# A change to a kernel

A Trainium2 kernel in Tile for eight cores. Each change is traced through the code before it is run; then its result is given, and at the end why.

## The inputs

From the reference program:

~~~python
kernel_name = 'mk_hybrid_d1_jaxref_r8_1bcb6a'
~~~

The reference program's inputs, by name, type and shape, before any split over the cores:

~~~text
L0_attn_a_hidden_states: bfloat16 [4, 512, 256]
L0_attn_a_Wq: bfloat16 [256, 256]
L0_attn_a_bq: bfloat16 [256]
L0_attn_a_Wk: bfloat16 [256, 256]
L0_attn_a_bk: bfloat16 [256]
L0_attn_a_Wv: bfloat16 [256, 256]
L0_attn_a_bv: bfloat16 [256]
L0_attn_a_Wo: bfloat16 [256, 256]
L0_attn_a_bo: bfloat16 [256]
L0_attn_a_latent_keys: bfloat16 [64, 256]
L0_attn_b_Wq: bfloat16 [256, 256]
L0_attn_b_Wk: bfloat16 [256, 256]
L0_attn_b_Wv: bfloat16 [256, 256]
L0_attn_b_Wo: bfloat16 [256, 256]
L0_attn_b_Wg1: bfloat16 [8, 256]
L0_attn_b_Wg2: bfloat16 [256, 8]
L0_attn_b_o_norm_weight: bfloat16 [8]
L0_ffn_Wsh_up: bfloat16 [2, 256, 128]
L0_ffn_Wsh_down: bfloat16 [2, 128, 256]
L0_ffn_Wrt_up: bfloat16 [16, 256, 128]
L0_ffn_Wrt_down: bfloat16 [16, 128, 256]
L0_ffn_W_router: bfloat16 [256, 16]
~~~

## The kernel

This version passes the check below. Lines that stand in the diff are not repeated here, as marked.

~~~python
import math
import numpy as np
import ml_dtypes
import concourse.bass as bass
from concourse import mybir
from concourse.replica_groups import get_cc_xor_peer_info
F32 = mybir.dt.float32
BF16 = mybir.dt.bfloat16
F16 = mybir.dt.float16
ALU = mybir.AluOpType
ACTF = mybir.ActivationFunctionType
AX = mybir.AxisListType
BIG = 1e30
MASK16 = 60000.0
N_EXP = 16
PTW = 768
OFF_A, OFF_B = 64, 576
Q_LO = (0, 64, 128, 192)
def input_shard_spec():
# ... lines 20 to 49 stand in the diff
    tri = np.where(np.arange(64)[None, :] >= (r % 64)[:, None], 3.0e38, 0.0)
    ind = (r[:, None] // 32 == np.arange(4)[None, :]) / 32.0
    m8 = (r[:, None] // 16 == np.arange(8)[None, :]) * 1.0
    m16 = (r[:, None] // 8 == np.arange(16)[None, :]) * 1.0
    kc = np.zeros((128, 4, 24), np.float32)
    for b in range(4):
        kc[r, b, 4 * b + r // 32] = -MASK16
        kc[:, b, 16] = 256.0
    e0 = np.zeros((128, 128), np.float32)
    e0[0] = 1.0
    rsc = np.where((r % 32 >= 8) & (r % 32 < 24), MASK16, 1.0).astype(np.float32)[:, None]
    t16 = np.concatenate([ident, ind, kc.reshape(128, 96), e0], 1).astype(np.float16)
    tb = np.concatenate([ident, tri, m8, m16], 1).astype(ml_dtypes.bfloat16)
    return t16, tb, rsc
def kernel(tc, ins, outs):
    from contextlib import ExitStack
    nc = tc.nc
    with ExitStack() as es:
        _body(tc, nc, ins, outs[0], es)
def _body(tc, nc, ins, out, es):
    V, S, G, T = nc.vector, nc.scalar, nc.gpsimd, nc.tensor
    W = {k.replace("L0_", ""): v for k, v in ins.items()}
    cpool = es.enter_context(tc.sbuf_pool(name="const", bufs=1))
    wpool = es.enter_context(tc.sbuf_pool(name="work", bufs=2))
    spool = es.enter_context(tc.sbuf_pool(name="small", bufs=4))
# ... lines 75 to 80 stand in the diff
        return psum.tile(shape, dt, tag="ps", name=name)
    prep_n = [0]
    def ps2(shape, dt=F32, name="psp"):
        prep_n[0] ^= 1
        return pacc.tile(shape, dt, tag=f"acc{prep_n[0]}", name=name)
    xown = ct([128, 2, 256], F16, name="xown")
    xpar = ct([128, 2, 256], F16, name="xpar")
    xkv = ct([128, 2, 4, 2, 64], F16, name="xkv")
    gath = ct([128, 2, 8, 256], name="gath")
    par = nc.sync.snap(nc.sync.partition_id() % 2)
    xin = ct([128, 2, 256], name="xin")
    xsrc = W["attn_a_hidden_states"][0].rearrange("(t i q s) d -> q t i s d", t=2, i=4, q=2, s=32)
    for t in range(2):
        nc.sync.dma_start(
            out=xin[:, t, :],
# ... lines 96 to 109 stand in the diff
    kconst = t16[:, 132:228].rearrange("p (b c) -> p b c", b=4)
    e0 = t16[:, 228:356]
    def load2(name, eng):
        t = ct([128, 2, 256], name="w_" + name)
        eng.dma_start(out=t[:], in_=W[name].rearrange("(t p) f -> p t f", p=128))
        return t
    nc.scalar.dma_start(out=tb[:], in_=tb_d[:])
    nc.scalar.dma_start(out=lat[:], in_=W["attn_a_latent_keys"][:, :])
    wq_a = load2("attn_a_Wq", nc.scalar)
    nc.scalar.dma_start(out=t16[:], in_=t16_d[:])
# ... lines 120 to 126 stand in the diff
    wr = ct([128, 2, 16], name="wr")
    nc.sync.dma_start(out=wr[:], in_=W["ffn_W_router"].rearrange("(p k) e -> p k e", k=2))
    wup = ct([128, 18, 2, 128], name="wup")
    wdn = ct([128, 18, 256], name="wdn")
    nc.sync.dma_start(out=wup[:, 0:2], in_=W["ffn_Wsh_up"].rearrange("e (p k) d -> p e k d", k=2))
    nc.sync.dma_start(out=wdn[:, 0:2], in_=W["ffn_Wsh_down"].rearrange("e p h -> p e h"))
    wq_b = load2("attn_b_Wq", nc.sync)
    wk_b = load2("attn_b_Wk", nc.sync)
    wv_b = load2("attn_b_Wv", nc.sync)
    wo_b = load2("attn_b_Wo", nc.sync)
    wg1 = ct([8, 256], name="wg1")
    nc.sync.dma_start(out=wg1[:], in_=W["attn_b_Wg1"][:, :])
    wg2 = ct([128, 2, 8], name="wg2")
    nc.sync.dma_start(out=wg2[:], in_=W["attn_b_Wg2"].rearrange("(t p) r -> p t r", p=128))
    for q in range(2):
        sl = slice(8 * q, 8 * q + 8)
# ... lines 143 to 187 stand in the diff
    latT = ct([128, 2, 64], name="latT")
# ... lines 189 to 195 stand in the diff
            op=ALU.mult,
# ... lines 197 to 238 stand in the diff
            T.matmul(pcm[:, k], lhsT=kslice(wv_a[:, j], k), rhs=woTa[:, j], start=(j == 0), stop=(j == 1))
    S.copy(out=cmat[:], in_=pcm[:])
# ... lines 241 to 346 stand in the diff
            pb = ps([128, 2, 256])
            for u in range(2):
                T.matmul(pb[:, u], lhsT=sel[:, 2 * i + u - 2], rhs=gT[:], start=True, stop=True)
            mid2 = cpool.tile([128, 2, 256], BF16, tag=f"mid2_{i}", name=f"mid2_{i}")
            V.tensor_tensor(out=mid2[:], in0=mids[i][:], in1=pb[:], op=ALU.mult)
            mids[i] = mid2
        def down(i, t):
# ... lines 354 to 384 stand in the diff
        inc0 = bin(peer.peer_dma_mask).count("1")
        cc.remote_dma(
            xpar[:].rearrange("p k t -> p (k t)"), xown[:].rearrange("p k t -> p (k t)"),
            remote_sem=cc.sems[0], pid=peer.peer_pid, routing_id=peer.peer_routing_id, dma_engine_mask=peer.peer_dma_mask,
        )
    cc.wait_inc(cc.sems[0], inc0, acquire=[xpar[:]])
# ... lines 391 to 476 stand in the diff
        sa = {(v, u): ps([128, 448], name="sa") for v in range(2) for u in range(2)}
        sb = [ps([128, 2, 192], name="sb") for u in range(2)]
        def mm(dst, v, u, k0, q0):
            T.matmul(dst, lhsT=KT[rr[u], g + v, k0:k0 + 128], rhs=QT[rr[u], g + v, q0:256], start=True, stop=True)
        for v in range(2):
            for u in range(2):
                mm(sa[v, u][:, 192:448], v, u, 0, 0)
            for u in range(2):
                mm(sa[v, u][:, 0:192], v, u, 128, 64)
            for u in range(2):
                S.activation(PT[:, 4 * (g + v) + j + u, 64:512], sa[v, u][:], ACTF.Exp)
        for v in range(2):
            for u in range(2):
                mm(sb[u][:, v, 64:192], v, u, 256, 128)
            for u in range(2):
                mm(sb[u][:, v, 0:64], v, u, 384, 192)
        for u in range(2):
            h0 = 4 * g + j + u
            hs = slice(h0, h0 + 5, 4)
            S.activation(PT[:, hs, 576:768], sb[u][:], ACTF.Exp)
            w1 = PT[0:64, hs, 64:448].rearrange("p h (a c) -> p h a c", a=2)[:, :, :, 0:64]
            w2 = PT[0:64, hs, 576:704].rearrange("p h (a c) -> p h a c", a=2)
            for w in (w1, w2):
                V.tensor_tensor(
                    out=w, in0=w, in1=tri[0:64].unsqueeze(1).unsqueeze(1).to_broadcast([64, 2, 2, 64]), op=ALU.min
                )
    def pv(p):
        g, j = 2 * (p // 2), 2 * (p % 2)
        for h in (4 * g + j, 4 * g + j + 1, 4 * g + j + 4, 4 * g + j + 5):
            for t, o, b, st, sp in (
                (0, 0, 1, True, False), (0, 256, 0, False, True),
                (1, 128, 1, True, False), (1, 384, 0, False, False), (1, 512, 3, False, False), (1, 640, 2, False, True),
            ):
# ... lines 510 to 551 stand in the diff
        for arm in tc.SwitchCoreId([mybir.EngineType.Pool], n=256):
            me = arm.logical % 8
            if me:
                peer = get_cc_xor_peer_info(arm.logical, me, node_id_4=arm.node_id_4)
                cc.remote_dma(
                    gath[:, t, me], x4[:, t],
                    remote_sem=cc.sems[1 + t], pid=peer.peer_pid, routing_id=peer.peer_routing_id,
                    dma_engine_mask=peer.peer_dma_mask,
                )
            else:
                n = 0
                for r in range(1, 8):
# ... lines 564 to 570 stand in the diff
        for r in range(1, 8):
            (nc.sync if r % 2 else nc.scalar).dma_start(out=ov[r // 2, r % 2, t], in_=gath[:, t, r])
~~~

## The check

Each version is built for the chip and then run in the instruction-level simulator with its race detector on. The run must end, and the outputs must be finite and agree with the reference within bounds. A version can fail by a data race, a semaphore race, a deadlock, NaN or inf, wrong values, a read of memory that it has not written, or a refusal by the build. The simulator fills memory that was never written with NaN and refuses most reads of bytes that still belong to an earlier tile. Tile gives a tile its slot at its first write; tiles of one tag take their slots in the order in which the code first writes them, while other ready work may be reordered; a deadlock over slots is found when the kernel is built.

## Change 1, to the kernel above

~~~diff
--- before.py
+++ after.py
@@ -20,30 +20,26 @@
     return {"L0_attn_a_hidden_states": (("core_a", "core_b"), None, None)}
 def _parity_tables():
     inv = 1.0 / 10000.0 ** (np.arange(0, 8, 2, dtype=np.float32) / np.float32(8))
-    out = np.zeros((2, 128, 128), np.float32)
+    fut = np.zeros((2, 128, 32), np.float32)
+    rot = np.zeros((2, 128, 6, 16), np.float32)
     r = np.arange(128)
+    def cs(chunk):
+        pos = (chunk * 32 + r % 32).astype(np.float32)
+        f = pos[:, None] * inv[None, :].astype(np.float32)
+        c, s = np.cos(f), np.sin(f)
+        return np.concatenate([c, c, -s, s], 1)
     for p in range(2):
         for t in range(2):
             chunk = 2 * (4 * t + r // 32) + p
-            pos = (chunk * 32 + r % 32).astype(np.float32)
-            f = pos[:, None] * inv[None, :].astype(np.float32)
-            c, s = np.cos(f), np.sin(f)
-            sc = np.float32(1.0 / math.sqrt(8))
-            out[p, :, 32 + t * 8:32 + t * 8 + 8] = np.concatenate([c, c], 1) * sc
-            out[p, :, 48 + t * 8:48 + t * 8 + 8] = np.concatenate([-s, s], 1) * sc
+            rot[p, :, t] = cs(chunk) * np.float32(1.0 / math.sqrt(8))
             for n in range(16):
                 b, w = n // 4, n % 4
                 kc = 2 * (2 * b + w % 2) + (p if w < 2 else 1 - p)
-                out[p, :, t * 16 + n] = np.where(kc == chunk, BIG, np.where(kc > chunk, -BIG, 0.0))
+                fut[p, :, t * 16 + n] = np.where(kc == chunk, BIG, np.where(kc > chunk, -BIG, 0.0))
         for b in range(4):
             w = r // 32
-            kc = 2 * (2 * b + w % 2) + np.where(w < 2, p, 1 - p)
-            pos = (kc * 32 + r % 32).astype(np.float32)
-            f = pos[:, None] * inv[None, :].astype(np.float32)
-            c, s = np.cos(f), np.sin(f)
-            out[p, :, 64 + b * 8:64 + b * 8 + 8] = np.concatenate([c, c], 1)
-            out[p, :, 96 + b * 8:96 + b * 8 + 8] = np.concatenate([-s, s], 1)
-    return out
+            rot[p, :, 2 + b] = cs(2 * (2 * b + w % 2) + np.where(w < 2, p, 1 - p))
+    return fut, rot.reshape(2, 128, 96).astype(np.float16)
 def _const_tables():
     r = np.arange(128)
     ident = np.eye(128, dtype=np.float32)
@@ -75,6 +71,7 @@
     mpool = es.enter_context(tc.sbuf_pool(name="mid", bufs=4))
     psum = es.enter_context(tc.psum_pool(name="psum", bufs=6))
     pacc = es.enter_context(tc.psum_pool(name="pacc", bufs=1))
+    ET = mybir.EngineType
     def ct(shape, dt=BF16, name=None):
         return cpool.tile(shape, dt, name=name)
     def ps(shape, dt=F32, name="ps"):
@@ -96,14 +93,17 @@
             in_=xsrc[bass.ds(par, 1), t].rearrange("q i s d -> (q i) s d"),
         )
     t16_np, tb_np, rsc_np = _const_tables()
+    fut_np, rot_np = _parity_tables()
     tb_d = nc.inline_tensor(tb_np, name="const_bf16")
     t16_d = nc.inline_tensor(t16_np, name="const_f16")
     rsc_d = nc.inline_tensor(rsc_np, name="const_f32")
-    ptab_d = nc.inline_tensor(_parity_tables(), name="parity_tables")
+    fut_d = nc.inline_tensor(fut_np, name="future_tables")
+    rot_d = nc.inline_tensor(rot_np, name="rope_tables")
     tb = ct([128, tb_np.shape[1]], name="tb")
     t16 = ct([128, t16_np.shape[1]], F16, name="t16")
     rsc = ct([128, 1], F32, name="rsc")
-    ptab = ct([128, 128], F32, name="ptab")
+    fut = ct([128, 32], F32, name="fut")
+    rot = ct([128, 96], F16, name="rot")
     lat = ct([64, 256], name="lat")
     ident, tri, m8, m16 = tb[:, 0:128], tb[:, 128:192], tb[:, 192:200], tb[:, 200:216]
     ident16, ind = t16[:, 0:128], t16[:, 128:132]
@@ -120,7 +120,7 @@
     bqv = ct([128, 2, 2], name="bqv")
     nc.scalar.dma_start(out=bqv[:, 0, :], in_=W["attn_a_bq"].rearrange("(t p) -> p t", p=128))
     wo_a = load2("attn_a_Wo", nc.scalar)
-    wv_a = load2("attn_a_Wv", nc.scalar)
+    wv_a = load2("attn_a_Wv", nc.sync)
     nc.sync.dma_start(out=bqv[:, 1, :], in_=W["attn_a_bv"].rearrange("(t p) -> p t", p=128))
     bo = ct([1, 256], name="bo")
     nc.sync.dma_start(out=bo[:], in_=W["attn_a_bo"].rearrange("(o f) -> o f", o=1))
@@ -143,45 +143,50 @@
         nc.sync.dma_start(out=wup[:, 2 + 8 * q:10 + 8 * q], in_=W["ffn_Wrt_up"][sl].rearrange("e (p k) d -> p e k d", k=2))
         nc.sync.dma_start(out=wdn[:, 2 + 8 * q:10 + 8 * q], in_=W["ffn_Wrt_down"][sl].rearrange("e p h -> p e h"))
     nc.sync.dma_start(out=rsc[:], in_=rsc_d[:])
-    nc.sync.dma_start(out=ptab[:], in_=ptab_d[bass.ds(par, 1)].rearrange("q p f -> (q p) f"))
+    nc.sync.dma_start(out=fut[:], in_=fut_d[bass.ds(par, 1)].rearrange("q p f -> (q p) f"))
+    nc.sync.dma_start(out=rot[:], in_=rot_d[bass.ds(par, 1)].rearrange("q p f -> (q p) f"))
     onorm = ct([128, 8], name="onorm")
     nc.sync.dma_start(out=onorm[:], in_=W["attn_b_o_norm_weight"][:].partition_broadcast(128))
-    V.memset(gath[:], 0.0)
+    G.memset(gath[:], 0.0)
     cc = es.enter_context(tc.collective(replica_groups=[list(range(8))], shared_outs=[xpar[:], gath[:]], sems=3))
-    mhalf = ct([128, 1], F32, name="mhalf")
+    es.enter_context(tc.manual_schedule(engines={ET.PE, ET.Activation, ET.DVE, ET.Pool}))
+    mhalf = ct([128, 16], F32, name="mhalf")
     V.memset(mhalf[:], -0.5)
-    rows = ct([128, 1280], F16, name="rows")
+    rows = ct([128, 256], F16, name="rows")
     V.memset(rows[:], 0.0)
     gpad = ct([128, 2, 128], F16, name="gpad")
     V.memset(gpad[:], 0.0)
-    Qt = ct([128, 2, 32, 32], F16, name="Qt")
-    V.memset(Qt[:], 0.0)
-    PT = ct([128, 32, PTW], name="PT")
-    V.memset(PT[:, :, 0:64], 0.0)
-    V.memset(PT[:, :, 512:576], 0.0)
     Vt = ct([128, 4, 32, 9], name="Vt")
     V.memset(Vt[:, :, :, 8:9], 1.0)
+    dummy = ct([128, 1], F32, name="dummy")
     def kslice(ap, k):
         return ap.rearrange("p (c k) -> p k c", k=2)[:, k]
-    def ln_tile(src, t, dsts):
-        st = spool.tile([128, 6], F32, name="st")
-        mv = spool.tile([128, 2], F32, name="mv")
-        V.bn_stats(out=st[:], in_=src[:, t])
-        V.bn_aggr(out=mv[:], in_=st[:])
-        rs = spool.tile([128, 1], F32, name="rs")
-        V.tensor_scalar(out=rs[:], in0=mv[:, 1:2], scalar1=1e-5, scalar2=None, op0=ALU.add)
-        G.tensor_tensor(out=rs[:], in0=rs[:], in1=mhalf[:], op=ALU.pow)
-        xn = wpool.tile([128, 256], F16, name="xn")
-        V.tensor_scalar(
-            out=xn[:], in0=src[:, t], scalar1=mv[:, 0:1], scalar2=rs[:], op0=ALU.subtract, op1=ALU.mult
-        )
-        px = ps([128, 2, 128], F16)
-        for k in range(2):
-            T.transpose(px[:, k], kslice(xn[:], k), ident16)
-        for eng, dst in dsts(px):
-            (S.copy if eng == "S" else V.tensor_copy)(out=dst[0], in_=dst[1])
     def tcols(t):
         return slice(t * 128, (t + 1) * 128)
+    class LN:
+        def __init__(self, src, t):
+            self.src, self.t = src[:, t], t
+        def stats(self):
+            st = spool.tile([128, 6], F32, name="st")
+            self.mv = spool.tile([128, 2], F32, name="mv")
+            V.bn_stats(out=st[:], in_=self.src)
+            V.bn_aggr(out=self.mv[:], in_=st[:])
+            self.rs = spool.tile([128, 1], F32, name="rs")
+            V.tensor_scalar(out=self.rs[:], in0=self.mv[:, 1:2], scalar1=1e-5, scalar2=None, op0=ALU.add)
+            G.tensor_tensor(out=self.rs[:], in0=self.rs[:], in1=mhalf[:, 0:1], op=ALU.pow)
+        def norm(self):
+            self.xn = wpool.tile([128, 256], F16, name="xn")
+            V.tensor_scalar(
+                out=self.xn[:], in0=self.src, scalar1=self.mv[:, 0:1], scalar2=self.rs[:], op0=ALU.subtract, op1=ALU.mult
+            )
+        def transpose(self):
+            self.px = ps([128, 2, 128], F16)
+            for k in range(2):
+                T.transpose(self.px[:, k], kslice(self.xn[:], k), ident16)
+        def rest(self, dst):
+            self.norm()
+            self.transpose()
+            V.tensor_copy(out=dst, in_=self.px[:])
     pt = ps([128, 2, 64], BF16)
     for j in range(2):
         T.transpose(pt[:, j], lat[:, j * 128:(j + 1) * 128], ident[0:64, 0:64])
@@ -189,7 +194,7 @@
     V.tensor_copy(out=latT[:], in_=pt[:])
     latbd = ct([128, 2, 8, 64], name="latbd")
     for j in range(2):
-        V.tensor_tensor(
+        (V, G)[j].tensor_tensor(
             out=latbd[:, j],
             in0=latT[:, j].unsqueeze(1).to_broadcast([128, 8, 64]),
             in1=m8.unsqueeze(2).to_broadcast([128, 8, 64]),
@@ -197,42 +202,101 @@
         )
     x1 = ct([128, 2, 256], F32, name="x1")
     xnT = ct([128, 2, 256], F16, name="xnT1")
-    for t in range(2):
-        ln_tile(xin, t, lambda px: [("V", (xnT[:, :, tcols(t)], px[:]))])
+    ln = [LN(xin, t) for t in range(2)]
+    ln[0].stats()
     amat = ct([128, 2, 1024], F16, name="amat")
     for j in range(2):
         for k in range(2):
             pa = ps([128, 512])
             T.matmul(pa[:], lhsT=kslice(wq_a[:, j], k), rhs=latbd[:, j], start=True, stop=True)
             S.activation(amat[:, k, j * 512:(j + 1) * 512], pa[:], ACTF.Copy, scale=0.25)
-    for j in range(2):
-        pc = ps([1, 512])
-        T.matmul(pc[:], lhsT=bqv[:, 0, j:j + 1], rhs=latbd[:, j], start=True, stop=True)
-        S.activation(rows[0:1, j * 512:(j + 1) * 512], pc[:], ACTF.Copy, scale=0.25)
-    def transpose_w(w, strided):
+    bqb = ct([128, 2, 128], name="bqb")
+    V.tensor_scalar(
+        out=bqb[:], in0=bqv[:, 0, :].unsqueeze(2).to_broadcast([128, 2, 128]), scalar1=0.25, scalar2=None, op0=ALU.mult
+    )
+    ln[0].rest(xnT[:, :, tcols(0)])
+    ln[1].stats()
+    ln[1].norm()
+    def transpose_w(w, strided, dst):
         pw = ps2([128, 2, 256], BF16)
         for a in range(2):
             for o in range(2):
                 src = kslice(w[:, o], a) if strided else w[:, o, a * 128:(a + 1) * 128]
                 T.transpose(pw[:, a, o * 128:(o + 1) * 128], src, ident)
-        return pw
-    pw = transpose_w(wo_a, False)
+        S.copy(out=dst, in_=pw[:])
+    w01 = [ct([128, 16, 64], F16, name=f"w01_{t}") for t in range(2)]
+    exs = [ct([128, 16, 64], F16, name=f"ex_{t}") for t in range(2)]
+    units = [(t, hh) for t in range(2) for hh in range(2)]
+    pls, v8s, d4s, rcs = {}, {}, {}, {}
+    def logits(t, hh):
+        pl = pls[t, hh] = ps([128, 8, 64])
+        for k in range(2):
+            T.matmul(pl[:], lhsT=xnT[:, k, tcols(t)], rhs=amat[:, k, hh * 512:(hh + 1) * 512], start=(k == 0), stop=False)
+        T.matmul(pl[:], lhsT=bqb[:, hh], rhs=latbd[:, hh], start=False, stop=True)
+    def maxes(t, hh):
+        pl = pls[t, hh]
+        v8 = v8s[t, hh] = ct([128, 8, 8], F32, name=f"v8_{t}{hh}")
+        for h in range(8):
+            V.max(out=v8[:, h], in_=pl[:, h])
+        nm = d4s[t, hh, 0] = ct([128, 8], F32, name=f"nm_{t}{hh}")
+        V.tensor_scalar(out=nm[:], in0=v8[:, :, 0], scalar1=-1.0, scalar2=None, op0=ALU.mult)
+        d4 = d4s[t, hh] = ct([128, 8, 4], F32, name=f"d4_{t}{hh}")
+        V.tensor_tensor(out=d4[:], in0=v8[:, :, 0:4], in1=v8[:, :, 0:1].to_broadcast([128, 8, 4]), op=ALU.subtract)
+        S.activation(d4[:], d4[:], ACTF.Exp)
+        for h in range(8):
+            S.activation(exs[t][:, hh * 8 + h], pl[:, h], ACTF.Exp, bias=nm[:, h:h + 1])
+    def mask(t, hh):
+        hsl = slice(hh * 8, hh * 8 + 8)
+        V.tensor_tensor(
+            out=w01[t][:, hsl], in0=pls[t, hh][:], in1=v8s[t, hh][:, :, 3:4].to_broadcast([128, 8, 64]), op=ALU.is_ge
+        )
+        s4 = spool.tile([128, 8], F32, name="s4")
+        rc = spool.tile([128, 8], F16, name="rc")
+        V.tensor_reduce(out=s4[:], in_=d4s[t, hh][:], axis=AX.X, op=ALU.add)
+        with nc.allow_low_precision("softmax weights are kept in fp16"):
+            V.reciprocal(out=rc[:], in_=s4[:])
+        V.tensor_tensor(
+            out=w01[t][:, hsl], in0=w01[t][:, hsl], in1=rc[:].unsqueeze(2).to_broadcast([128, 8, 64]), op=ALU.mult
+        )
+    def weigh(t, hh):
+        hsl = slice(hh * 8, hh * 8 + 8)
+        V.tensor_tensor(out=exs[t][:, hsl], in0=exs[t][:, hsl], in1=w01[t][:, hsl], op=ALU.mult)
+    wTs = [ct([128, 8, 128], F16, name=f"wT{t}") for t in range(2)]
+    def wtrans(t, q):
+        pq = ps([128, 4, 128], F16)
+        for u in range(4):
+            T.transpose(pq[:, u], exs[t][:, (4 * q + u) * 2:(4 * q + u) * 2 + 2, :], ident16)
+        (S.copy if q == 0 else V.tensor_copy)(out=wTs[t][:, 4 * q:4 * q + 4], in_=pq[:])
+    bmat = ct([128, 8, 256], F16, name="bmat")
+    cmat = ct([128, 2, 256], F16, name="cmat")
+    def attn_out(t):
+        po = ps([128, 256])
+        for k in range(2):
+            T.matmul(po[:], lhsT=xnT[:, k, tcols(t)], rhs=cmat[:, k], start=(k == 0), stop=False)
+        T.matmul(po[:], lhsT=e0, rhs=rows[:], start=False, stop=False)
+        for kt in range(8):
+            T.matmul(po[:], lhsT=wTs[t][:, kt], rhs=bmat[:, kt], start=False, stop=(kt == 7))
+        V.tensor_tensor(out=x1[:, t], in0=po[:], in1=xin[:, t], op=ALU.add)
+    logits(0, 0)
+    logits(0, 1)
+    ln[1].transpose()
+    V.tensor_copy(out=xnT[:, :, tcols(1)], in_=ln[1].px[:])
+    logits(1, 0)
+    logits(1, 1)
     woTa = ct([128, 2, 256], name="woTa")
-    S.copy(out=woTa[:], in_=pw[:])
-    bmat = ct([128, 8, 256], F16, name="bmat")
+    maxes(0, 0)
+    transpose_w(wo_a, False, woTa[:])
+    maxes(0, 1)
+    mask(0, 0)
     for kk in range(4):
         pb = ps2([128, 2, 256])
         for u in range(2):
             kt = 2 * kk + u
-            j = kt // 4
             T.matmul(
-                pb[:, u],
-                lhsT=latbd[:, j, (kt % 4) * 2:(kt % 4) * 2 + 2, :],
-                rhs=woTa[:, j],
+                pb[:, u], lhsT=latbd[:, kt // 4, (kt % 4) * 2:(kt % 4) * 2 + 2, :], rhs=woTa[:, kt // 4],
                 start=True, stop=True,
             )
         S.copy(out=bmat[:, 2 * kk:2 * kk + 2], in_=pb[:])
-    cmat = ct([128, 2, 256], F16, name="cmat")
     pcm = ps2([128, 2, 256])
     for k in range(2):
         for j in range(2):
@@ -241,106 +305,76 @@
     pbr = ps2([1, 256])
     for j in range(2):
         T.matmul(pbr[:], lhsT=bqv[:, 1, j:j + 1], rhs=woTa[:, j], start=(j == 0), stop=(j == 1))
-    V.tensor_tensor(out=rows[0:1, 1024:1280], in0=pbr[:], in1=bo[:], op=ALU.add)
-    w01 = [ct([128, 16, 64], F16, name=f"w01_{t}") for t in range(2)]
-    exs = [ct([128, 16, 64], F16, name=f"ex_{t}") for t in range(2)]
-    v8 = ct([128, 2, 16, 8], F32, name="v8")
-    units = [(t, hh) for t in range(2) for hh in range(2)]
-    pls = {}
-    for t, hh in units:
-        pl = ps([128, 8, 64])
-        pls[t, hh] = pl
-        for k in range(2):
-            T.matmul(pl[:], lhsT=xnT[:, k, tcols(t)], rhs=amat[:, k, hh * 512:(hh + 1) * 512], start=(k == 0), stop=False)
-        T.matmul(pl[:], lhsT=e0, rhs=rows[:, hh * 512:(hh + 1) * 512], start=False, stop=True)
-    for t, hh in units:
-        pl = pls[t, hh]
-        hsl = slice(hh * 8, hh * 8 + 8)
-        for h in range(8):
-            V.max(out=v8[:, t, hh * 8 + h], in_=pl[:, h])
-        vv = v8[:, t, hsl]
-        d4 = spool.tile([128, 8, 4], F32, name="d4")
-        s4 = spool.tile([128, 8], F32, name="s4")
-        nb = spool.tile([128, 8], F32, name="nb")
-        V.tensor_tensor(out=d4[:], in0=vv[:, :, 0:4], in1=vv[:, :, 0:1].to_broadcast([128, 8, 4]), op=ALU.subtract)
-        S.activation(d4[:], d4[:], ACTF.Exp)
-        V.tensor_reduce(out=s4[:], in_=d4[:], axis=AX.X, op=ALU.add)
-        S.activation(s4[:], s4[:], ACTF.Ln)
-        V.scalar_tensor_tensor(out=nb[:], in0=s4[:], scalar=-1.0, in1=vv[:, :, 0], op0=ALU.mult, op1=ALU.subtract)
-        V.tensor_tensor(out=w01[t][:, hsl], in0=pl[:], in1=vv[:, :, 3:4].to_broadcast([128, 8, 64]), op=ALU.is_ge)
-        for h in range(8):
-            S.activation(exs[t][:, hh * 8 + h], pl[:, h], ACTF.Exp, bias=nb[:, h:h + 1])
-        V.tensor_tensor(out=exs[t][:, hsl], in0=exs[t][:, hsl], in1=w01[t][:, hsl], op=ALU.mult)
-    for t in range(2):
-        wT = wpool.tile([128, 8, 128], F16, name="wT")
-        for q in range(2):
-            pq = ps([128, 4, 128], F16)
-            for u in range(4):
-                T.transpose(pq[:, u], exs[t][:, (4 * q + u) * 2:(4 * q + u) * 2 + 2, :], ident16)
-            if q == 0:
-                S.copy(out=wT[:, 0:4], in_=pq[:])
-            else:
-                V.tensor_copy(out=wT[:, 4:8], in_=pq[:])
-        po = ps([128, 256])
-        for k in range(2):
-            T.matmul(po[:], lhsT=xnT[:, k, tcols(t)], rhs=cmat[:, k], start=(k == 0), stop=False)
-        T.matmul(po[:], lhsT=e0, rhs=rows[:, 1024:1280], start=False, stop=False)
-        for kt in range(8):
-            T.matmul(po[:], lhsT=wT[:, kt], rhs=bmat[:, kt], start=False, stop=(kt == 7))
-        V.tensor_tensor(out=x1[:, t], in0=po[:], in1=xin[:, t], op=ALU.add)
+    maxes(1, 0)
+    V.tensor_tensor(out=rows[0:1], in0=pbr[:], in1=bo[:], op=ALU.add)
+    weigh(0, 0)
+    wtrans(0, 0)
+    mask(0, 1)
+    weigh(0, 1)
+    wtrans(0, 1)
+    maxes(1, 1)
+    mask(1, 0)
+    attn_out(0)
+    weigh(1, 0)
+    wtrans(1, 0)
+    ln = [LN(x1, t) for t in range(2)]
+    ln[0].stats()
+    mask(1, 1)
+    weigh(1, 1)
+    S.activation(dummy[:], exs[1][:, 15, 0:1], ACTF.Gelu)
+    wtrans(1, 1)
+    attn_out(1)
     sel = ct([128, 16, 128], F16, name="sel")
     G.tensor_copy(out=sel[:], in_=ident16[:, 0:16].unsqueeze(2).to_broadcast([128, 16, 128]))
+    Qt = ct([128, 2, 32, 32], F16, name="Qt")
+    Kt = ct([128, 4, 32, 32], F16, name="Kt")
+    PT = ct([128, 32, PTW], name="PT")
     wqg = ct([128, 2, 512], name="wqg")
     wkv = ct([128, 2, 512], name="wkv")
-    for w, dst in ((wq_b, wqg[:, :, 0:256]), (wk_b, wkv[:, :, 0:256]), (wv_b, wkv[:, :, 256:512])):
-        pw = transpose_w(w, True)
-        S.copy(out=dst, in_=pw[:])
-    pw = transpose_w(wo_b, False)
     woTb = ct([128, 2, 256], name="woTb")
-    S.copy(out=woTb[:], in_=pw[:])
-    pg = ps2([8, 256], BF16)
-    for o in range(2):
-        T.transpose(pg[:, o * 128:(o + 1) * 128], wg2[:, o], ident)
     wg2T = ct([8, 256], name="wg2T")
-    S.copy(out=wg2T[:], in_=pg[:])
-    pg2 = ps2([128, 2, 256])
-    for k in range(2):
-        T.matmul(pg2[:, k], lhsT=kslice(wg1[:], k), rhs=wg2T[:], start=True, stop=True)
-    S.copy(out=wqg[:, :, 256:512], in_=pg2[:])
-    def ffn(src, emit):
+    fill = [
+        lambda: transpose_w(wq_b, True, wqg[:, :, 0:256]),
+        lambda: transpose_w(wk_b, True, wkv[:, :, 0:256]),
+        lambda: transpose_w(wv_b, True, wkv[:, :, 256:512]),
+        lambda: transpose_w(wo_b, False, woTb[:]),
+    ]
+    def gate_weights():
+        pg = ps2([8, 256], BF16)
+        for o in range(2):
+            T.transpose(pg[:, o * 128:(o + 1) * 128], wg2[:, o], ident)
+        S.copy(out=wg2T[:], in_=pg[:])
+        pg2 = ps2([128, 2, 256])
+        for k in range(2):
+            T.matmul(pg2[:, k], lhsT=kslice(wg1[:], k), rhs=wg2T[:], start=True, stop=True)
+        S.copy(out=wqg[:, :, 256:512], in_=pg2[:])
+    def ffn(src, ln, fill, emit):
         xT = wpool.tile([128, 2, 256], F16, name="xT")
-        pr = None
+        gT = wpool.tile([128, 256], F16, name="gT")
+        pr = ps([128, 2, 16], name="pr")
         r8 = spool.tile([128, 2, 8], F32, name="r8")
         rn = spool.tile([128, 2], F32, name="rn")
-        rsum = spool.tile([128, 2], F32, name="rsum")
-        re = spool.tile([128, 2, 16], F32, name="re")
-        pg = None
-        gT = wpool.tile([128, 256], F16, name="gT")
-        for t in range(2):
-            ln_tile(src, t, lambda px: [("V", (xT[:, :, tcols(t)], px[:]))])
-            pr = ps([128, 16])
+        th = spool.tile([128, 2, 16], F32, name="th")
+        for t in range(2):
+            ln[t].rest(xT[:, :, tcols(t)])
+            if t == 0:
+                ln[1].stats()
             for k in range(2):
-                T.matmul(pr[:], lhsT=xT[:, k, tcols(t)], rhs=wr[:, k], start=(k == 0), stop=(k == 1))
-            V.max(out=r8[:, t], in_=pr[:])
-            V.tensor_scalar(out=rn[:, t:t + 1], in0=r8[:, t, 0:1], scalar1=-1.0, scalar2=None, op0=ALU.mult)
-            S.activation(re[:, t], pr[:], ACTF.Exp, bias=rn[:, t:t + 1], accum_out=rsum[:, t:t + 1])
-            V.reciprocal(out=rsum[:, t:t + 1], in_=rsum[:, t:t + 1])
-            V.scalar_tensor_tensor(
-                out=re[:, t], in0=pr[:], scalar=r8[:, t, 1:2], in1=re[:, t], op0=ALU.is_ge, op1=ALU.mult
-            )
-            V.tensor_scalar(out=gpad[:, t, 0:16], in0=re[:, t], scalar1=rsum[:, t:t + 1], scalar2=None, op0=ALU.mult)
-            pg = ps([128, 128], F16)
-            T.transpose(pg[:], gpad[:, t], ident16)
-            V.tensor_copy(out=gT[:, tcols(t)], in_=pg[:])
+                T.matmul(pr[:, t], lhsT=xT[:, k, tcols(t)], rhs=wr[:, k], start=(k == 0), stop=(k == 1))
+            for _ in range(2):
+                if fill:
+                    fill.pop(0)()
         acc = [pacc.tile([128, 256], F32, tag=f"acc{t}", name=f"acc{t}") for t in range(2)]
         mids = [None] * 9
-        pus = [None] * 9
         def up(i):
             pu = ps([128, 2, 256])
             for u in range(2):
                 for k in range(2):
                     T.matmul(pu[:, u], lhsT=wup[:, 2 * i + u, k], rhs=xT[:, k], start=(k == 0), stop=(k == 1))
-            mid = mpool.tile([128, 2, 256], BF16, name="mid")
+            if i == 0:
+                mid = cpool.tile([128, 2, 256], BF16, tag="mid2_0", name="mid2_0")
+            else:
+                mid = mpool.tile([128, 2, 256], BF16, name="mid")
             S.activation(mid[:], pu[:], ACTF.Gelu)
             mids[i] = mid
         def gate(i):
@@ -354,31 +388,67 @@
             for u in range(2):
                 e = 2 * i + u
                 T.matmul(acc[t][:], lhsT=mids[i][:, u, tcols(t)], rhs=wdn[:, e], start=(e == 0), stop=(e == 17))
+        for t in range(2):
+            V.max(out=r8[:, t], in_=pr[:, t])
+        V.tensor_scalar(out=rn[:], in0=r8[:, :, 0], scalar1=-0.5, scalar2=None, op0=ALU.mult)
+        for t in range(2):
+            S.activation(th[:, t], pr[:, t], ACTF.Tanh, scale=0.5, bias=rn[:, t:t + 1])
+        re = spool.tile([128, 2, 16], F32, name="re")
+        rsum = spool.tile([128, 2], F32, name="rsum")
+        V.tensor_scalar(out=re[:], in0=th[:], scalar1=-1.0, scalar2=1.0, op0=ALU.mult, op1=ALU.add)
+        V.reciprocal(out=re[:], in_=re[:])
+        V.scalar_tensor_tensor(out=re[:], in0=th[:], scalar=1.0, in1=re[:], op0=ALU.add, op1=ALU.mult)
+        V.tensor_reduce(out=rsum[:], in_=re[:], axis=AX.X, op=ALU.add)
+        V.reciprocal(out=rsum[:], in_=rsum[:])
+        for t in range(2):
+            V.scalar_tensor_tensor(
+                out=re[:, t], in0=pr[:, t], scalar=r8[:, t, 1:2], in1=re[:, t], op0=ALU.is_ge, op1=ALU.mult
+            )
+        V.tensor_tensor(out=gpad[:, :, 0:16], in0=re[:], in1=rsum[:].unsqueeze(2).to_broadcast([128, 2, 16]), op=ALU.mult)
         up(0)
         up(1)
+        up(2)
+        pg = ps([128, 256], F16)
+        for t in range(2):
+            T.transpose(pg[:, tcols(t)], gpad[:, t], ident16)
+        V.tensor_copy(out=gT[:], in_=pg[:])
         down(0, 0)
-        for i in range(2, 9):
+        gate(1)
+        for i in range(3, 9):
             up(i)
             gate(i - 1)
-            if i > 2:
-                down(i - 2, 0)
+            down(i - 2, 0)
         gate(8)
         down(7, 0)
-        down(8, 0)
-        emit(0, acc[0])
-        for i in range(9):
+        for i in range(8):
             down(i, 1)
+            if i == 2:
+                down(8, 0)
+                emit(0, acc[0])
+        down(8, 1)
         emit(1, acc[1])
     x2 = ct([128, 2, 256], F32, name="x2")
-    ffn(x1, lambda t, a: V.tensor_tensor(out=x2[:, t], in0=a[:], in1=x1[:, t], op=ALU.add))
-    Kt = ct([128, 4, 32, 32], F16, name="Kt")
+    ln3 = []
+    def emit1(t, a):
+        V.tensor_tensor(out=x2[:, t], in0=a[:], in1=x1[:, t], op=ALU.add)
+        ln3.append(LN(x2, t))
+        ln3[t].stats()
+        if t == 0:
+            ln3[t].norm()
+    fill.append(gate_weights)
+    ffn(x1, ln, fill, emit1)
+    G.memset(Qt[:], 0.0)
     for b in range(4):
         G.tensor_copy(out=Kt[:, b, :, 8:32], in_=kconst[:, b].unsqueeze(1).to_broadcast([128, 32, 24]))
+    V.memset(PT[:, :, 0:64], 0.0)
+    V.memset(PT[:, :, 512:576], 0.0)
     for t in range(2):
-        ln_tile(x2, t, lambda px: [
-            ("V", (xown[:, :, tcols(t)], px[:])),
-            ("S", (xkv[:, :, 2 * t:2 * t + 2, 0], px[:].rearrange("p k (b s) -> p k b s", b=2))),
-        ])
+        if t:
+            ln3[t].norm()
+        ln3[t].transpose()
+        px = ln3[t].px
+        V.tensor_copy(out=xown[:, :, tcols(t)], in_=px[:])
+        S.copy(out=xkv[:, :, 2 * t:2 * t + 2, 0], in_=px[:].rearrange("p k (b s) -> p k b s", b=2))
     inc0 = 16
     for arm in tc.SwitchCoreId([mybir.EngineType.Pool], n=256):
         peer = get_cc_xor_peer_info(arm.logical, 1, node_id_4=arm.node_id_4)
@@ -391,86 +461,99 @@
     qc = ct([128, 2, 256], F16, name="qc")
     kc = ct([128, 4, 256], F16, name="kc")
     sig = ct([128, 2, 256], F32, name="sig")
-    def rope(pq, dst, cmp, ctl, stl):
-        a = wpool.tile([128, 32, 8], F32, name="ra")
-        b = wpool.tile([128, 32, 8], F32, name="rb")
-        V.tensor_tensor(out=a[:], in0=pq, in1=ctl.unsqueeze(1).to_broadcast([128, 32, 8]), op=ALU.mult)
-        V.tensor_tensor(out=b[:, :, 0:4], in0=pq[:, :, 4:8], in1=stl[:, 0:4].unsqueeze(1).to_broadcast([128, 32, 4]), op=ALU.mult)
-        V.tensor_tensor(out=b[:, :, 4:8], in0=pq[:, :, 0:4], in1=stl[:, 4:8].unsqueeze(1).to_broadcast([128, 32, 4]), op=ALU.mult)
-        V.tensor_tensor(out=cmp, in0=a[:], in1=b[:], op=ALU.add)
-        G.tensor_copy(out=dst, in_=cmp)
-    pqc = None
+    def rope(pq, i, dst, cmp):
+        raw = wpool.tile([128, 32, 8], F16, name="raw")
+        S.copy(out=raw[:].rearrange("p h d -> p (h d)"), in_=pq)
+        a = wpool.tile([128, 32, 8], F16, name="ra")
+        b = wpool.tile([128, 32, 8], F16, name="rb")
+        c = rot[:, 16 * i:16 * i + 8]
+        s = rot[:, 16 * i + 8:16 * i + 16]
+        cv = cmp.rearrange("p (h d) -> p h d", d=8)
+        V.tensor_tensor(out=a[:], in0=raw[:], in1=c.unsqueeze(1).to_broadcast([128, 32, 8]), op=ALU.mult)
+        V.tensor_tensor(out=b[:, :, 0:4], in0=raw[:, :, 4:8], in1=s[:, 0:4].unsqueeze(1).to_broadcast([128, 32, 4]), op=ALU.mult)
+        V.tensor_tensor(out=b[:, :, 4:8], in0=raw[:, :, 0:4], in1=s[:, 4:8].unsqueeze(1).to_broadcast([128, 32, 4]), op=ALU.mult)
+        V.tensor_tensor(out=cv, in0=a[:], in1=b[:], op=ALU.add)
+        G.tensor_copy(out=dst, in_=cv)
     qTc = ct([128, 2, 256], F16, name="qTc")
+    pqgs = []
     for t in range(2):
         pqg = ps([128, 512])
+        pqgs.append(pqg)
         for k in range(2):
             T.matmul(pqg[:], lhsT=xown[:, k, tcols(t)], rhs=wqg[:, k], start=(k == 0), stop=(k == 1))
-        rope(
-            pqg[:, 0:256].rearrange("p (h d) -> p h d", d=8), Qt[:, t, :, 0:8], qc[:, t].rearrange("p (h d) -> p h d", d=8),
-            ptab[:, 32 + 8 * t:40 + 8 * t], ptab[:, 48 + 8 * t:56 + 8 * t],
-        )
-        S.activation(sig[:, t], pqg[:, 256:512], ACTF.Exp, scale=-1.0)
-        pqc = ps([128, 2, 128], F16)
+    for t in range(2):
+        rope(pqgs[t][:, 0:256], t, Qt[:, t, :, 0:8], qc[:, t])
+        S.activation(sig[:, t], pqgs[t][:, 256:512], ACTF.Tanh, scale=0.5)
+    S.activation(dummy[:], sig[:, 1, 0:1], ACTF.Exp)
+    V.tensor_copy(out=xkv[:, :, :, 1], in_=xpar[:].rearrange("p k (b s) -> p k b s", b=4))
+    V.scalar_tensor_tensor(
+        out=sig[:].rearrange("p t (h d) -> p (t h) d", d=8), in0=sig[:].rearrange("p t (h d) -> p (t h) d", d=8),
+        scalar=1.0, in1=onorm[:].unsqueeze(1).to_broadcast([128, 64, 8]), op0=ALU.add, op1=ALU.mult,
+    )
+    pqc = ps([128, 2, 256], F16)
+    for t in range(2):
         for f in range(2):
-            T.transpose(pqc[:, f], qc[:, t, 128 * f:128 * f + 128], ident16)
-        S.copy(out=qTc[:, :, tcols(t)], in_=pqc[:])
-    V.tensor_copy(out=xkv[:, :, :, 1], in_=xpar[:].rearrange("p k (b s) -> p k b s", b=4))
-    kbd = ct([128, 2, 16, 16], F16, name="kbd")
+            T.transpose(pqc[:, f, tcols(t)], qc[:, t, 128 * f:128 * f + 128], ident16)
+    S.copy(out=qTc[:], in_=pqc[:])
     pkm = pacc.tile([128, 2, 16], F32, tag="acc0", name="pkm")
+    def kmean(b):
+        for f in range(2):
+            T.matmul(pkm[:, f, 4 * b:4 * b + 4], lhsT=kc[:, b, 128 * f:128 * f + 128], rhs=ind, start=True, stop=True)
     for b in range(4):
         pkv = ps([128, 512])
         for k in range(2):
             T.matmul(pkv[:], lhsT=xkv[:, k, b], rhs=wkv[:, k], start=(k == 0), stop=(k == 1))
-        rope(
-            pkv[:, 0:256].rearrange("p (h d) -> p h d", d=8), Kt[:, b, :, 0:8], kc[:, b].rearrange("p (h d) -> p h d", d=8),
-            ptab[:, 64 + 8 * b:72 + 8 * b], ptab[:, 96 + 8 * b:104 + 8 * b],
-        )
+        rope(pkv[:, 0:256], 2 + b, Kt[:, b, :, 0:8], kc[:, b])
         S.copy(out=Vt[:, b, :, 0:8], in_=pkv[:, 256:512].rearrange("p (h d) -> p h d", d=8))
-        for f in range(2):
-            T.matmul(pkm[:, f, 4 * b:4 * b + 4], lhsT=kc[:, b, 128 * f:128 * f + 128], rhs=ind, start=True, stop=True)
+        if b:
+            kmean(b - 1)
+    kmean(3)
+    kbd = ct([128, 2, 16, 16], F16, name="kbd")
     for f in range(2):
         V.tensor_tensor(
             out=kbd[:, f], in0=pkm[:, f].unsqueeze(1).to_broadcast([128, 16, 16]),
             in1=m16.unsqueeze(2).to_broadcast([128, 16, 16]), op=ALU.mult,
         )
-    V.tensor_scalar(out=sig[:], in0=sig[:], scalar1=1.0, scalar2=None, op0=ALU.add)
-    V.reciprocal(out=sig[:], in_=sig[:])
-    G.tensor_tensor(
-        out=sig[:].rearrange("p t (h d) -> p (t h) d", d=8), in0=sig[:].rearrange("p t (h d) -> p (t h) d", d=8),
-        in1=onorm[:].unsqueeze(1).to_broadcast([128, 64, 8]), op=ALU.mult,
-    )
     KT = ct([128, 8, 512], F16, name="KT")
     QT = ct([128, 8, 256], F16, name="QT")
     g8 = ct([128, 2, 32, 8], F32, name="g8")
     thr = ct([128, 2, 32], F32, name="thr")
-    pgts = []
-    gts = []
+    gts = ct([128, 2, 32, 16], F32, name="gts")
+    pgts = {}
     for f in range(2):
-        hf = slice(16 * f, 16 * f + 16)
-        for t in range(2):
-            pgt = ps([128, 16, 16])
+        for t in range(2):
+            pgt = pgts[f, t] = ps([128, 16, 16])
             T.matmul(pgt[:], lhsT=qTc[:, f, tcols(t)], rhs=kbd[:, f], start=True, stop=True)
-            gt = wpool.tile([128, 16, 16], F32, name="gt")
+    def gate_add(f):
+        for t in range(2):
             V.tensor_tensor(
-                out=gt[:], in0=pgt[:], in1=ptab[:, 16 * t:16 * t + 16].unsqueeze(1).to_broadcast([128, 16, 16]), op=ALU.add
+                out=gts[:, t, 16 * f:16 * f + 16], in0=pgts[f, t][:],
+                in1=fut[:, 16 * t:16 * t + 16].unsqueeze(1).to_broadcast([128, 16, 16]), op=ALU.add,
             )
-            for h in range(16):
-                V.max(out=g8[:, t, 16 * f + h], in_=gt[:, h])
-            V.tensor_scalar(out=thr[:, t, hf], in0=g8[:, t, hf, 3], scalar1=-1e29, scalar2=None, op0=ALU.max)
-            V.tensor_tensor(
-                out=Qt[:, t, hf, 8:24], in0=gt[:], in1=thr[:, t, hf].unsqueeze(2).to_broadcast([128, 16, 16]), op=ALU.is_lt
-            )
+    def gating(gp):
+        hs = slice(8 * gp, 8 * gp + 8)
+        for t in range(2):
+            for h in range(8 * gp, 8 * gp + 8):
+                V.max(out=g8[:, t, h], in_=gts[:, t, h])
+        V.tensor_scalar(out=thr[:, :, hs], in0=g8[:, :, hs, 3], scalar1=-1e29, scalar2=None, op0=ALU.max)
+        V.tensor_tensor(
+            out=Qt[:, :, hs, 8:24], in0=gts[:, :, hs], in1=thr[:, :, hs].unsqueeze(3).to_broadcast([128, 2, 8, 16]), op=ALU.is_lt
+        )
+    def ktrans(gp):
+        pk = ps([128, 2, 512], F16, name="pk")
+        for v in range(2):
+            g = 2 * gp + v
+            for b in range(4):
+                T.transpose(pk[:, v, b * 128:(b + 1) * 128], Kt[:, b, 4 * g:4 * g + 4, :], ident16)
+        S.copy(out=KT[:, 2 * gp:2 * gp + 2], in_=pk[:])
+    def qtrans(gp):
+        pq = ps([128, 2, 256], F16, name="pq")
+        for v in range(2):
+            g = 2 * gp + v
+            for t in range(2):
+                T.transpose(pq[:, v, tcols(t)], Qt[:, t, 4 * g:4 * g + 4, :], ident16)
+        V.tensor_scalar(out=QT[:, 2 * gp:2 * gp + 2], in0=pq[:], scalar1=rsc[:], scalar2=None, op0=ALU.mult)
     po = [pacc.tile([128, 32, 9], F32, tag=f"acc{t}", name=f"po{t}") for t in range(2)]
-    def qk(g):
-        hs = slice(4 * g, 4 * g + 4)
-        pk = ps([128, 512], F16)
-        for b in range(4):
-            T.transpose(pk[:, b * 128:(b + 1) * 128], Kt[:, b, hs, :], ident16)
-        (S.copy if g < 2 else V.tensor_copy)(out=KT[:, g], in_=pk[:])
-        pq = ps([128, 256], F16)
-        for t in range(2):
-            T.transpose(pq[:, tcols(t)], Qt[:, t, hs, :], ident16)
-        V.tensor_scalar(out=QT[:, g], in0=pq[:], scalar1=rsc[:], scalar2=None, op0=ALU.mult)
     def scores(p):
         g, j = 2 * (p // 2), 2 * (p % 2)
         rr = [slice(32 * (j + u), 32 * (j + u) + 32) for u in range(2)]
@@ -510,42 +593,67 @@
                 T.matmul(po[t][:, h], lhsT=PT[:, h, o:o + 128], rhs=Vt[:, b, h], start=st, stop=sp)
     fin = ct([128, 2, 256], F16, name="fin")
     finT = ct([128, 2, 256], F16, name="finT")
-    def epilogue(f, t):
+    def epilogue(f, tail):
         hf = slice(16 * f, 16 * f + 16)
         fs = slice(128 * f, 128 * f + 128)
-        sq = wpool.tile([128, 16, 9], F32, name="sq")
-        S.activation(sq[:], po[t][:, hf], ACTF.Square)
-        ms = spool.tile([128, 16], F32, name="ms")
-        V.tensor_reduce(out=ms[:], in_=sq[:, :, 0:8], axis=AX.X, op=ALU.add)
-        V.scalar_tensor_tensor(out=ms[:], in0=sq[:, :, 8], scalar=8e-6, in1=ms[:], op0=ALU.mult, op1=ALU.add)
-        S.activation(ms[:], ms[:], ACTF.Ln, scale=0.125)
-        S.activation(ms[:], ms[:], ACTF.Exp, scale=-0.5)
-        on = wpool.tile([128, 16, 8], F32, name="on")
-        V.tensor_tensor(out=on[:], in0=po[t][:, hf, 0:8], in1=ms[:].unsqueeze(2).to_broadcast([128, 16, 8]), op=ALU.mult)
-        V.tensor_tensor(out=fin[:, t, fs], in0=on[:].rearrange("p h d -> p (h d)"), in1=sig[:, t, fs], op=ALU.mult)
-        pf = ps([128, 128], F16)
-        T.transpose(pf[:], fin[:, t, fs], ident16)
-        V.tensor_copy(out=finT[:, f, tcols(t)], in_=pf[:])
-    qk(0)
-    qk(1)
+        mss = []
+        for t in range(2):
+            sq = wpool.tile([128, 16, 9], F32, name="sq")
+            S.activation(sq[:], po[t][:, hf], ACTF.Square)
+            ms = spool.tile([128, 16], F32, name="ms")
+            V.tensor_reduce(out=ms[:], in_=sq[:, :, 0:8], axis=AX.X, op=ALU.add)
+            V.scalar_tensor_tensor(out=ms[:], in0=sq[:, :, 8], scalar=8e-6, in1=ms[:], op0=ALU.mult, op1=ALU.add)
+            if tail:
+                S.activation(ms[:], ms[:], ACTF.Sqrt, scale=0.5)
+            else:
+                V.tensor_scalar(out=ms[:], in0=ms[:], scalar1=0.5, scalar2=None, op0=ALU.mult)
+                G.tensor_tensor(out=ms[:], in0=ms[:], in1=mhalf[:], op=ALU.pow)
+            mss.append(ms)
+        yield
+        for t in range(2):
+            ms = mss[t]
+            if tail:
+                V.reciprocal(out=ms[:], in_=ms[:])
+            on = wpool.tile([128, 16, 8], F32, name="on")
+            V.tensor_tensor(out=on[:], in0=po[t][:, hf, 0:8], in1=ms[:].unsqueeze(2).to_broadcast([128, 16, 8]), op=ALU.mult)
+            V.tensor_tensor(out=fin[:, t, fs], in0=on[:].rearrange("p h d -> p (h d)"), in1=sig[:, t, fs], op=ALU.mult)
+            pf = ps([128, 128], F16)
+            T.transpose(pf[:], fin[:, t, fs], ident16)
+            V.tensor_copy(out=finT[:, f, tcols(t)], in_=pf[:])
+    gate_add(0)
+    ktrans(0)
+    ktrans(1)
+    gating(0)
+    qtrans(0)
+    gate_add(1)
+    ktrans(2)
+    ktrans(3)
+    ep = epilogue(0, False)
     for p in range(8):
         scores(p)
         if p % 2 == 0 and p < 6:
-            qk(p + 2)
-            qk(p + 3)
+            gating(p // 2 + 1)
+            qtrans(p // 2 + 1)
         if p >= 1:
             pv(p - 1)
         if p == 5:
-            epilogue(0, 0)
-            epilogue(0, 1)
+            next(ep)
+        if p == 7:
+            next(ep, None)
+    S.activation(dummy[:], PT[:, 31, 767:768], ACTF.Sqrt)
     pv(7)
+    for _ in epilogue(1, True):
+        S.activation(dummy[:], mhalf[:, 0:1], ACTF.Gelu)
     x3 = ct([128, 2, 256], F32, name="x3")
+    ln5 = []
     for t in range(2):
-        epilogue(1, t)
         pw = ps([128, 256])
         for f in range(2):
             T.matmul(pw[:], lhsT=finT[:, f, tcols(t)], rhs=woTb[:, f], start=(f == 0), stop=(f == 1))
         V.tensor_tensor(out=x3[:, t], in0=pw[:], in1=x2[:, t], op=ALU.add)
+        ln5.append(LN(x3, t))
+        if t == 0:
+            ln5[t].stats()
     x4 = ct([128, 2, 256], name="x4")
     def emit2(t, a):
         V.tensor_tensor(out=x4[:, t], in0=a[:], in1=x3[:, t], op=ALU.add)
@@ -564,7 +672,7 @@
                     p = get_cc_xor_peer_info(arm.logical + r, r, node_id_4=arm.node_id_4)
                     n += bin(p.peer_dma_mask).count("1")
                 cc.wait_inc(cc.sems[1 + t], n, acquire=[gath[:, t]])
-    ffn(x3, emit2)
+    ffn(x3, ln5, [], emit2)
     ov = out.rearrange("b (t i q s) d -> b q t i s d", t=2, i=4, q=2, s=32)
     for t in range(2):
         nc.sync.dma_start(out=ov[0, 0, t], in_=x4[:, t])
~~~

### Trace

1. The hunks in order.
 - Tables: the `_parity_tables` result becomes `fut` [2,128,32] f32 and `rot` [2,128,96] f16.
 - `ET` is added. `ptab` becomes `fut` and `rot`. The `wv_a` load moves to the sync queue.
 - `G.memset(gath)`, `manual_schedule` on four engines, `mhalf` [128,16], `rows` [128,256], `dummy`. `Qt` and `PT` are made later.
 - `ln_tile` becomes class `LN`. One `latbd` half goes to G.
 - Attention A is split into `logits/maxes/mask/weigh/wtrans/attn_out`, with `bqb` for the query bias. PSUM tags `ps` (6) and `acc0/acc1`.
 - Weight preparation for attention B becomes the list `fill` plus the function `gate_weights`, writing `wqg`, `wkv`, `woTb`, `wg2T`.
 - `ffn(src, ln, fill, emit)`: router by Tanh, a different order of `up/gate/down`, `mid2_0` written directly.
 - `emit1`, then `xown`/`xkv`.
 - `rope` through an f16 `raw`; `sig` by Tanh; `kmean` delayed by one trip; `gts`, `gating`, `ktrans`, `qtrans`.
 - `epilogue` becomes a generator; `ln5` feeds the second `ffn`.

2. Tables. For n in 16, `fut` gets column `t * 16 + n`, 32 columns in all. `rot[p, :, t]` for t=0,1 and `rot[p, :, 2 + b]` for b=0..3 fill all 6 rows of 16: c,c is 8 wide, -s,s is 8 wide. `rope` reads `16 * i` to `16 * i + 16` with i = t or 2+b, so the last end is 96. These agree.

3. Do the slots of `ps` run out in attention A once four engines keep program order? Live at `logits(1, 1)`: four `pl` tiles, with `px` of `ln[1]` freed by its `V.tensor_copy`. The next `ps` tile is in `wtrans(0, 0)`, after `maxes(0, 0)` and `mask(0, 0)`, the last readers of `pls[0, 0]`. Five or fewer are needed of six. `ps2` tiles in the acc tags are each read by a copy (or the `rows` add) before the tag returns. Every wait points backward in program order, so no cycle forms.

4. Are the bias rows right? `bqb[:, hh]` is 0.25*bq repeated over 128 columns; as `lhsT` against `latbd[:, hh]` it adds the same bias row to all 128 tokens. The old `rows[0:1, 0:1024]` held the same quantity. `rows` is zeroed, and row 0 is written by `V.tensor_tensor(out=rows[0:1]...)` before `attn_out(0)` reads it through `e0`. Closed.

5. Softmax: `exs` is exp(x - max), using `nm`; the sum over `d4` of the top four gives `rc`; `w01` times `rc` scales it. `mask` runs before `weigh` for each unit: (0,0), (0,1), (1,0), (1,1). Values agree with the former Ln form. The f16 reciprocal is inside `allow_low_precision`.

6. Now `fill`. The list holds four lambdas: `wq_b`, `wk_b`, `wv_b`, `wo_b`. Then `fill.append(gate_weights)` makes five. Who runs them? Only
 `for _ in range(2):` / `if fill:` / `fill.pop(0)()`
 inside `for t in range(2):` of `ffn`. By hand: t=0 pops `wq_b` and `wk_b`; t=1 pops `wv_b` and `wo_b`. Four pops, and the list is left holding `gate_weights`. Is it popped elsewhere? The rest of `ffn` is printed: `up`, `gate`, `down`, the router, the loops over `down`; none touches `fill`. After `ffn(x1, ln, fill, emit1)` the next lines are `G.memset(Qt[:], 0.0)` and the `Kt` loop. The second call is `ffn(x3, ln5, [], emit2)`, with an empty list. Nothing else names `gate_weights`.

7. What does that leave unwritten? `gate_weights` alone holds `S.copy(out=wg2T[:], ...)` and `S.copy(out=wqg[:, :, 256:512], in_=pg2[:])`. The first lambda writes only `wqg[:, :, 0:256]`. The former code ran the gate block inline; its lines are removed. So columns 256 to 511 of both k rows of `wqg` have no writer.

8. Who reads them? `T.matmul(pqg[:], lhsT=xown[:, k, tcols(t)], rhs=wqg[:, k], ...)` streams all 512 columns, at t=0, k=0 already. Half of that operand was never written. `wqg` is a `const` tile with its own tag in a pool of `bufs=1`, so no earlier tile under that tag supplies data. The simulator's fill there is NaN. No later write repairs it before the read.

9. Does an earlier stop exist? Router: `re` = (1+th)/(1-th), which is exp(x-max) for tanh of half the difference. The reciprocal argument 1-th is at least 1, since x-max is at most 0. `rsum` and the second-largest threshold match the former code. `gpad[:, :, 0:16]` lies over a zeroed `gpad`.

10. FFN order: `up(0..2)` make three `pu` tiles; `pr` is still held until its is_ge read, which comes earlier in V's order. `mid` with bufs 4 starts at i=1, and `gate(i - 1)` frees each. `mids[0]` goes straight to `mid2_0`, ungated, matching the loop `gate(1)`, `gate(2..8)`; shared experts 0 and 1 are the pair i=0. `acc[0]` takes `down(0..7, 0)`, then `down(8, 0)` in the second loop after `down(2, 1)`, before `emit(0, ...)`. Start and stop flags are at e=0 and e=17. Closed.

11. Remaining places. The `scores` tiles are 4 `sa` plus 2 `sb`, six slots, each read by an Exp in the same call. The factor from `sig`: (1+tanh(x/2)) is twice the sigmoid, and the 0.5 scale on `ms` yields 1/sqrt(ss/2), half of 1/sqrt(ss/8); the product is right. `next(ep)` at p=5 follows `pv(4)`, while heads 0 to 15 finish at `pv(3)`. G operands `mhalf`, `rs`, `ms` and `cmp` are in SBUF, which matters because the Trainium skill's PSUM page bars GpSimd from PSUM. `ktrans` is called for 0..3, `qtrans` and `gating` for 0 and then p=0,2,4 giving 1..3. All close.

12. Weighing: the missing call is fixed at build time and is met on every schedule, at the first `pqg` matmul. No earlier fault turned up. The first bad event is a matmul reading SBUF bytes that nothing wrote; should the simulator report only the resulting NaN, the same cause would appear under that name. The forecast is failure by a read of never-written memory.

Verdict before the run: it reads memory that it has not written, or goes out of bounds (chance of passing: 4 in 100).

### Result

The version read memory that it had not written, or went out of bounds.

~~~text
concourse.bass_interp.WorkerFailure: Worker process crashed during simulation: 1 (exit code 1), 2 (exit code 1), 3 (exit code 1), 4 (exit code 1), 5 (exit code 1), 6 (exit code 1), 7 (exit code 1), 8 (exit code 1)
Worker 1 raised RuntimeError: Attempt to read data for sbuf tensor wqg_470 (id: 87) accessed memory that's partially uninitialized
(The other workers' errors are in this exception's `raised`, and on stderr.)
~~~

## Trying a fix

Steps 6 to 8 of the trace found this fault. Worker 1's message names `wqg_470` (id 87) as partially uninitialized: columns 256 to 511, left unwritten because five `fill` entries meet four pops. The repair must supply a fifth pop before the `pqg` matmuls; `range(3)` gives six chances and leaves the weight preparation inside `ffn`.

~~~diff
--- before.py
+++ after.py
@@ -362,5 +362,5 @@
             for k in range(2):
                 T.matmul(pr[:, t], lhsT=xT[:, k, tcols(t)], rhs=wr[:, k], start=(k == 0), stop=(k == 1))
-            for _ in range(2):
+            for _ in range(3):
                 if fill:
                     fill.pop(0)()
~~~

The first trip now pops three entries and the second the last two, so `gate_weights` writes `wg2T` and the upper half of `wqg` before the first `pqg` matmul. Its two PSUM tiles alternate over `acc0` and `acc1`, are each copied by `S`, and precede the first `down`, so no cycle forms. The second `ffn` has an empty list. What remains is the risk of a later fault, in values or a race, that the early stop hid. Chance of passing: 87 in 100.

The patched version passed the check.

The run confirms that `gate_weights` has to run before the `pqg` matmuls, and shows no later fault behind the early stop; the patched version was not run on a chip. `range(3)` cures the fault, adds no wait of its own and gives up no part of the change. It still rests on a count: six chances for five entries, so a seventh entry would be left over again. A fifth pop is not the only repair, as the try had it: a direct call of `gate_weights()` before the `pqg` matmuls would also write those columns.

## Why change 1 failed

A call put in a list like `fill` runs only when it is popped, and the simulator refuses most reads of bytes that nothing wrote, the `pqg` matmul's among them. Before the change the gate block stood inline ahead of the first `ffn`, so no count could leave it out.

A chip would be harmed as well, by the code itself: the gate product would use whatever bytes SBUF held, so `sig` and the output would be wrong (not run).

The trace in hindsight. The forecast of the trace was right, and steps 6 to 8 decided it; they hold against the printed lines.

Step 3's slot count rests partly on how the `ps` and `pacc` pools behave under `manual_schedule`. The failing run reached simulation, so its build found no slot deadlock. The patched version differs only in one count and passed, which bears out steps 9 to 11 as far as the check goes.

To carry over. When inline work is moved into a list of deferred calls, count the entries, late appends included, against the pops on every trip of the draining loop, and find the first reader of what the last entry writes.
